# A change to a kernel

A Trainium2 kernel in raw Bass. Each change is traced through the code before it is run; then its result is given, and at the end why.

## The inputs

From the reference program:

~~~python
kernel_name = 'mk_decoder_postln_d4_seqx_r4_60b82e'
~~~

The reference program's inputs, by name, type and shape:

~~~text
x: float32 [8, 100, 256]
ctx_1024: float32 [8, 361, 256]
mask_SxS_bc0: bool [100, 100]
mask_Bx1xSxS2_ik0: int32 [8, 1, 100, 361]
L0_attn_Wq: float32 [256, 256]
L0_attn_Wk: float32 [256, 256]
L0_attn_Wv: float32 [256, 256]
L0_attn_Wo: float32 [256, 256]
L0_xattn_Wq: float32 [256, 256]
L0_xattn_bq: float32 [256]
L0_xattn_Wk: float32 [256, 256]
L0_xattn_bk: float32 [256]
L0_xattn_Wv: float32 [256, 256]
L0_xattn_bv: float32 [256]
L0_xattn_Wp: float32 [256, 256]
L0_xattn_bp: float32 [256]
L0_ffn_weight: float32 [256, 256]
L0_ffn_ln_gamma: float32 [256]
L0_ffn_ln_beta: float32 [256]
L1_attn_w_in: float32 [1024, 256]
L1_attn_w_conv: float32 [512, 1, 4]
L1_attn_w_xproj: float32 [96, 512]
L1_attn_w_dt: float32 [512, 64]
L1_attn_b_dt: float32 [512]
L1_attn_A_log: float32 [512, 16]
L1_attn_D: float32 [512]
L1_attn_w_out: float32 [256, 512]
L1_xattn_Wq: float32 [256, 1024]
L1_xattn_bq: float32 [1024]
L1_xattn_Wk: float32 [256, 1024]
L1_xattn_bk: float32 [1024]
L1_xattn_Wv: float32 [256, 1024]
L1_xattn_bv: float32 [1024]
L1_xattn_Wo: float32 [1024, 256]
L1_xattn_bo: float32 [256]
L1_ffn_wq: float32 [256, 256]
L1_ffn_wk: float32 [256, 256]
L1_ffn_wv: float32 [256, 256]
L1_ffn_wp: float32 [256, 256]
L1_ffn_wo: float32 [256, 256]
L1_ffn_ln1_g: float32 [256]
L1_ffn_ln1_b: float32 [256]
L1_ffn_ln2_g: float32 [256]
L1_ffn_ln2_b: float32 [256]
L1_ffn_sel_w: float32 [256, 32]
L1_ffn_keys: float32 [32, 256, 128]
L1_ffn_values: float32 [32, 128, 256]
L2_attn_norm_w: float32 [256]
L2_attn_Wq: float32 [256, 256]
L2_attn_Wk: float32 [256, 256]
L2_attn_Wv: float32 [256, 256]
L2_attn_Wbeta: float32 [8, 256]
L2_attn_bbeta: float32 [8]
L2_attn_Wig: float32 [8, 256]
L2_attn_big: float32 [8]
L2_attn_Wog: float32 [8, 256]
L2_attn_bog: float32 [8]
L2_attn_Wout: float32 [256, 256]
L2_attn_bout: float32 [256]
L2_xattn_Wq: float32 [256, 256]
L2_xattn_Wk: float32 [256, 256]
L2_xattn_Wv: float32 [256, 256]
L2_xattn_hist_W: float32 [256, 512]
L2_xattn_hist_b: float32 [512]
L2_xattn_hist_ln_g: float32 [512]
L2_xattn_hist_ln_b: float32 [512]
L2_xattn_ctx_W1: float32 [512, 128]
L2_xattn_ctx_b1: float32 [128]
L2_xattn_ctx_W2: float32 [128, 1]
L2_xattn_ctx_b2: float32 [1]
L2_xattn_kg_W1: float32 [512, 256]
L2_xattn_kg_b1: float32 [256]
L2_xattn_kg_ln_g: float32 [256]
L2_xattn_kg_ln_b: float32 [256]
L2_xattn_kg_W2: float32 [256, 144]
L2_xattn_kg_b2: float32 [144]
L2_xattn_proj_W: float32 [256, 256]
L2_xattn_proj_b: float32 [256]
L2_ffn_gate_w: float32 [15, 256]
L2_ffn_fc1_w: float32 [15, 512, 256]
L2_ffn_fc1_b: float32 [15, 512]
L2_ffn_geglu_mult: float32 [15, 256]
L2_ffn_fc2_w: float32 [15, 256, 256]
L2_ffn_fc2_b: float32 [15, 256]
L2_ffn_s_fc1_w: float32 [1024, 256]
L2_ffn_s_fc1_b: float32 [1024]
L2_ffn_s_geglu_mult: float32 [512]
L2_ffn_s_fc2_w: float32 [256, 512]
L2_ffn_s_fc2_b: float32 [256]
L3_attn_wqk: float32 [256, 256]
L3_attn_wov: float32 [256, 256]
L3_xattn_W_q: float32 [256, 256]
L3_xattn_W_k: float32 [256, 256]
L3_xattn_W_v: float32 [256, 256]
L3_xattn_W_o: float32 [256, 256]
L3_ffn_g_shared: float32 [256]
L3_ffn_W1_s: float32 [2, 256, 1024]
L3_ffn_b1_s: float32 [2, 1024]
L3_ffn_W2_s: float32 [2, 1024, 256]
L3_ffn_b2_s: float32 [2, 256]
L3_ffn_g_routed: float32 [256]
L3_ffn_W1_r: float32 [8, 256, 1024]
L3_ffn_b1_r: float32 [8, 1024]
L3_ffn_W2_r: float32 [8, 1024, 256]
L3_ffn_b2_r: float32 [8, 256]
L3_ffn_centroids: float32 [256, 8]
~~~

## The kernel

This version passes the check below. Parts that the changes do not touch are left out, as marked.

~~~python
from collections import namedtuple
from contextlib import ExitStack, contextmanager
import numpy as np
import concourse.bass as bass
import concourse.mybir as mybir
F32 = mybir.dt.float32
F32R = mybir.dt.float32r
I32 = mybir.dt.int32
U8 = mybir.dt.uint8
ALU = mybir.AluOpType
ACT = mybir.ActivationFunctionType
AX = mybir.AxisListType
B, S, D = 8, 100, 256
# ... lines 14 to 16 left out
TOK = B * S
# ... lines 18 to 21 left out
TURN = 4
TAP_PITCH = S + 2
# ... lines 24 to 30 left out
def turns_of(nc, n):
    if n == 1:
        yield 0
# ... lines 34 to 47 stand in the diff
    steps = 1 if bias is None else 2
    dve.wait_ge(s.y_ready, j + 1)
    dve.tensor_tensor(st.resid[:, j, :], y, x_b, ALU.add).then_inc(s.resid_ready, 1)
    if bias is not None:
# ... lines 52 to 55 left out
def norm_stats_vector(dve, st, s, j=0):
# ... lines 57 to 59 left out
def normalise_vector(dve, st, s, j=0, gain=None, shift=None):
# ... lines 61 to 71 left out
def rstd_pool(pool, st, s, j=0, eps=1e-5):
# ... lines 73 to 76 left out
def store_pool(pool, st, s, x_b, j=0):
    pool.wait_ge(s.xnew_ready, j + 1)
    pool.tensor_copy(x_b, st.xnew[:, j, :]).then_inc(s.x_stored, 1)
def turn_tensor(pe, st, s, bank, j=0):
    pe.wait_ge(s.xnew_ready, j + 1)
    for k in range(KT):
        last = pe.transpose(st.ps[:, bank, k * S:(k + 1) * S], st.xnew[:, j, k * P:(k + 1) * P], st.ident[0:S, 0:S])
    last.then_inc(s.xnew_turned, 1)
def store_scalar(act, st, s, bank, xt_b, j=0):
    act.wait_ge(s.xnew_turned, j + 1)
    act.activation(xt_b, st.ps[:, bank, 0:KT * S].rearrange("p (k t) -> p k t", k=KT), ACT.Copy)
# ... lines 88 to 90 left out
    wide = State()
    wide.ps, wide.ident, wide.minus_half, wide.xnew = st.ps, st.ident, st.minus_half, st.X
    wide.resid = sb("all_resid", [S, B, D])
    wide.stats, wide.meanvar = sb("all_stats", [S, B, 6]), sb("all_meanvar", [S, B, 2])
    wide.vareps, wide.rstd = sb("all_vareps", [S, B]), sb("all_rstd", [S, B])
# ... lines 96 to 103 left out
def attention(nc, st, name, heads, hd, cross, w, bias=None, plus_one=False, mask=None, mask_dram=None,
# ... lines 105 to 151 left out
    with ExitStack() as ctx:
# ... lines 153 to 156 left out
            norm.xnew = sb("xnew", [S, B, D])
# ... lines 158 to 174 left out
        kern_cur = sb("kern_cur", [S, per_turn, heads * 9]) if conv else None
        mask_i = sb("mask_i", [S, 2, KEYS], I32) if mask_dram is not None else None
# ... lines 177 to 194 stand in the diff
                for bank in (0, 1):
                    n = max([place[x] // 2 + 1 for x in items if place[x] % 2 == bank], default=0)
                    if n:
                        eng.wait_ge(side_copied[bank], n)
# ... lines 199 to 232 left out
            def _(pool):
# ... lines 234 to 271 left out
                for n in sorted(table):
# ... lines 273 to 278 left out
                    for x in table[n]:
# ... lines 280 to 285 left out
                        if kind == "y":
                            rstd_pool(pool, norm, s, j)
                            if inner:
                                pool.tensor_tensor(x_b(j), norm.resid[:, j, :], x_b(j), ALU.add).then_inc(s.x_summed, 1)
                        if kind == "norm" and not inner:
                            store_pool(pool, norm, s, x_b(j), j)
                    if n == -1:
                        tokens(1)
            @block.tensor
# ... lines 295 to 572 left out
def quad_attention(nc, st, name, w, bias=None, plus_one=False, rope=None, mask_dram=None):
# ... lines 574 to 579 left out
    with ExitStack() as ctx:
        def sb(n, shape, dt=F32):
            return ctx.enter_context(nc.sbuf_tensor(f"{name}_{n}", shape, dt))
# ... lines 583 to 596 left out
        mask_b = sb("mask_b", [S, 2, KEYS]) if mask_dram is not None else None
        s_sb = sb("s_sb", [S, 3, 2, KEYS]) if mask_dram is not None else None
        sems = ["vals_set", "probs_set", "shift_set", "x_biased",
                "q_ready", "q_copied", "k_ready", "k_copied", "v_ready", "v_copied",
# ... lines 601 to 607 stand in the diff
            pair_tile = lambda a: st.ps[0:S, S_BANK + 2 * a:S_BANK + 2 * a + 2, 0:KEYS]
# ... lines 609 to 665 left out
                def _(sp):
                    for j in range(B):
                        if j >= 2:
                            sp.wait_ge(s.mask_ready, j - 1)
                        sp.dma_start(mask_i[:, j % 2, :], mask_dram[j]).then_inc((s.mask_loaded0, s.mask_loaded1)[j % 2], 16)
# ... lines 671 to 990 left out
def self_heads(nc, st, name, w, bias=None, mask=None, conv=None):
    H, HD = 16, 16
    G = PER_QUAD
    T_BANK, O_BANK, SIDE = 4, 6, 7
    HALF = B // 2
    with ExitStack() as ctx:
        def sb(n, shape, dt=F32):
            return ctx.enter_context(nc.sbuf_tensor(f"{name}_{n}", shape, dt))
# ... lines 999 to 1011 left out
        sems = ["vals_set", "kept_set", "x_biased", "q_ready", "q_even_copied", "q_odd_copied", "k_ready", "k_copied", "v_ready", "v_copied",
# ... lines 1013 to 1019 stand in the diff
# ... lines 1020 to 1053 left out
                def _(sp):
                    for j in range(B):
                        if j >= 2:
                            sp.wait_ge(s.conv_ready, G * (j - 1))
                        sp.dma_start(taps[:, j % 2, :], conv.windows(j)).then_inc((s.taps_loaded0, s.taps_loaded1)[j % 2], 16)
# ... lines 1059 to 1074 left out
            def _(pe):
# ... lines 1076 to 1157 left out
                for part in range(KT):
# ... lines 1159 to 1165 stand in the diff
                            project("q", 1, part)
                    if 1 <= j <= B:
                        turn(G * j - 2)
# ... lines 1169 to 1179 left out
                    if j < B:
                        if conv:
                            convolve(G * j + 2)
                        turn(G * j)
                    if j + 1 < B:
# ... lines 1185 to 1190 stand in the diff
                        turn(G * j + 1)
# ... lines 1192 to 1348 left out
def wide_heads(nc, st, name, w, bias):
# ... lines 1350 to 1376 left out
    with ExitStack() as ctx:
        def sb(n, shape, dt=F32):
            return ctx.enter_context(nc.sbuf_tensor(f"{name}_{n}", shape, dt))
# ... lines 1380 to 1394 left out
# ... lines 1395 to 1401 stand in the diff
# ... lines 1402 to 1683 left out
def l0_ffn(nc, st, dram):
# ... lines 1685 to 1687 left out
    with ExitStack() as ctx:
        def sb(n, shape, dt=F32):
            return ctx.enter_context(nc.sbuf_tensor(f"l0f_{n}", shape, dt))
# ... lines 1691 to 1695 left out
        absmax, gmax = sb("absmax", [S, 1]), sb("gmax", [S, 4])
# ... lines 1697 to 1703 stand in the diff
                pool.wait_ge(s.mv_done, B)
# ... lines 1705 to 1710 left out
            def _(pe):
                pe.wait_ge(s.ones_set, 1)
                pe.wait_ge(s.wabs_ready, 1)
                pe.matmul(st.ps[:, 0, 0:1], ones[:], wabs[:], start=True, stop=True).then_inc(s.wsum_ready, 1)
            @block.vector
            def _(dve):
# ... lines 1717 to 1747 left out
                dve.wait_ge(s.g_step, 2)
                dve.tensor_scalar(gmax[:, 2:3], gmax[:, 1:2], QB, None, ALU.mult).then_inc(s.g_step, 1)
                dve.wait_ge(s.g_step, 3)
                dve.tensor_scalar(xq[:], xq[:], gmax[:, 2:3], QB - EPS, ALU.mult, ALU.min).then_inc(s.xq_done, 1)
# ... lines 1752 to 1758 stand in the diff
                    rstd_pool(pool, wide, s, j)
# ... lines 1760 to 1773 left out
            def _(act):
                for j in range(B):
                    act.wait_ge(s.xq_turned, j + 1)
                    act.activation(xqT[:, j], st.ps[:, j, 0:KT * S].rearrange("p (k t) -> p k t", k=KT), ACT.Copy).then_inc(s.xqT_ready, 1)
                for j in range(B):
                    store_scalar(act, wide, s, j, st.XT[:, :, j, :], j)
# ... lines 1780 to 1788 left out
def l1_attn(nc, st, dram):
# ... lines 1790 to 1799 left out
    with ExitStack() as ctx:
        def sb(n, shape, dt=F32):
            return ctx.enter_context(nc.sbuf_tensor(f"l1a_{n}", shape, dt))
# ... lines 1803 to 1806 left out
        with ExitStack() as ctx2:
            def sb2(n, shape, dt=F32):
                return ctx2.enter_context(nc.sbuf_tensor(f"l1a_{n}", shape, dt))
            hpad = sb2("hpad", [P, M, B, pad + S])
            vraw, ev, lg = (sb2(n, [P, M, TOK]) for n in ("vraw", "ev", "lg"))
# ... lines 1812 to 1823 stand in the diff
# ... lines 1824 to 1905 left out
        with ExitStack() as ctx2:
            def sb2(n, shape):
                return ctx2.enter_context(nc.sbuf_tensor(f"l1a_{n}", shape, F32))
# ... lines 1909 to 1922 left out
# ... lines 1923 to 1929 stand in the diff
                    i, m = divmod(rest, M)
                    return j, i, m, n // M
                def wait_rows(eng, g):
                    eng.wait_ge(rows_loaded[g % RING], 16 * (g // RING + 1))
# ... lines 1934 to 2010 left out
                def _(pe):
                    for n in range(steps):
                        j, i, m, g = step(n)
                        pe.wait_ge(*((s.zc_pool, pool_before(n) + 1) if on_pool(n) else (s.zc_dve, dve_before(n) + 1)))
                        if j == 1 and i == 0:
# ... lines 2016 to 2022 stand in the diff
                    rstd_pool(pool, wide, s, j)
            @block.tensor
            def _(pe):
                for j in range(B):
                    for k in range(M):
                        last = pe.matmul(st.ps[0:S, j, 0:D], gate[:, k, j * S:(j + 1) * S], w_out[:, k, :], start=(k == 0), stop=(k == M - 1))
                    last.then_inc(s.y_ready, 1)
                for j in range(B):
                    turn_tensor(pe, wide, s, j, j)
            @block.scalar
            def _(act):
                for j in range(B):
                    store_scalar(act, wide, s, j, st.XT[:, :, j, :], j)
            @block.vector
            def _(dve):
                all_norms_vector(dve, wide, s, lambda j: norm_sum_vector(dve, wide, s, st.ps[0:S, j, 0:D], st.X[:, j, :], None, j))
GATE_SEMS = ["logits_ready", "score_ready", "score_step", "top_ready", "picked_ready", "left_ready", "gate_step",
             "gate_ready", "gate_turned", "gateT_stored", "first_loaded"]
class Gate:
    def __init__(self, nc, ctx, name, experts, top, ones_in_front, ones_behind, turns_per_gate=1):
        def sb(n, shape):
            return ctx.enter_context(nc.sbuf_tensor(f"{name}_{n}", shape, F32))
# ... lines 2045 to 2047 left out
        self.scores = sb("scores", [S, B, experts + self.marks])
# ... lines 2049 to 2053 left out
        self.dram = nc.dram_tensor(f"{name}_gates", (self.width, turns_per_gate, TOK), F32).ap()
# ... lines 2055 to 2089 left out
    def __init__(self, nc, ctx, name, unit_cols, dram_w):
        self.cols, self.dram = unit_cols, dram_w
        self.slots = [ctx.enter_context(nc.sbuf_tensor(f"{name}_landing{i}", [P, unit_cols], F32)) for i in range(2)]
# ... lines 2093 to 2095 left out
def experts(nc, st, name, kind, units, weights_in, gate, gate_row, inputs, b2):
# ... lines 2097 to 2105 left out
    with ExitStack() as ctx:
        def sb(n, shape, dt=F32):
            return ctx.enter_context(nc.sbuf_tensor(f"{name}_{n}", shape, dt))
# ... lines 2109 to 2116 left out
        hg_high, hg_low = sb("hg_high", [P, 2, TOK]), sb("hg_low", [P, 2, TOK])
# ... lines 2118 to 2124 stand in the diff
                return part[sl][:, k * up * P + m * P:k * up * P + (m + 1) * P]
# ... lines 2126 to 2170 left out
                def _(pool):
                    for n, (_, x) in enumerate(inputs[1:], 1):
                        pool.wait_ge(s.x_cut, n + 1)
                        pool.wait_ge(s.x_split, n)
                        pool.tensor_tensor(x_low[n][:].bitcast(F32R), x, x_high[n][:], ALU.subtract).then_inc(s.x_split, 1)
# ... lines 2176 to 2261 left out
            def _(dve):
# ... lines 2263 to 2299 left out
                run(dve, body)
                dve.wait_ge(s.y_done, 2 * units)
                for m in range(2):
                    dve.tensor_copy(halves(yT, m), st.ps[:, 2 * m:2 * m + 2, 0:HALF]).then_inc(s.y_copied, 1)
def experts_tail(nc, st, name):
# ... lines 2305 to 2311 stand in the diff
                    rstd_pool(pool, wide, s, j)
            @block.tensor
            def _(pe):
                for j in range(B):
                    for m in range(KT):
                        last = pe.transpose(st.ps[0:S, j, m * P:(m + 1) * P], y[:, m, j, :], st.ident)
                    last.then_inc(s.y_ready, 1)
                for j in range(B):
                    turn_tensor(pe, wide, s, j, j)
            @block.scalar
            def _(act):
                for j in range(B):
                    store_scalar(act, wide, s, j, st.XT[:, :, j, :], j)
            @block.vector
            def _(dve):
                all_norms_vector(dve, wide, s, lambda j: norm_sum_vector(dve, wide, s, st.ps[0:S, j, 0:D], st.X[:, j, :], None, j))
def l2_ffn(nc, st, dram):
    E, TOP, EPS = 15, 3, 1e-20
    with ExitStack() as ctx:
        sb = lambda n, shape: ctx.enter_context(nc.sbuf_tensor(f"l2f_{n}", shape, F32))
        st.yT = sb("yT", [P, KT, TOK])
# ... lines 2333 to 2339 stand in the diff
            @block.gpsimd
            def _(pool):
                gate.pool_marks(pool, s)
            @block.tensor
            def _(pe):
                gate.tensor_logits(pe, st, s, st.XT, st.w["f8gate"].rearrange("p (k e) -> p k e", k=KT))
                gate.tensor_turn(pe, st, s)
            @block.scalar
            def _(act):
                act.wait_ge(s.score_step, 2)
                act.activation(raw[:], raw[:], ACT.Exp).then_inc(s.exp_done, 1)
                gate.scalar_store(act, st, s)
# ... lines 2352 to 2377 left out
def l3_ffn(nc, st, dram):
    E, TOP, EPS = 8, 2, float(np.finfo(np.float32).eps)
    with ExitStack() as ctx:
        sb = lambda n, shape: ctx.enter_context(nc.sbuf_tensor(f"l3f_{n}", shape, F32))
        st.yT = sb("yT", [P, KT, TOK])
# ... lines 2383 to 2389 stand in the diff
            @block.gpsimd
            def _(pool):
                gate.pool_marks(pool, s)
            @block.tensor
            def _(pe):
                gate.tensor_logits(pe, st, s, st.XT, st.w["f11gate"].rearrange("p (k e) -> p k e", k=KT))
                gate.tensor_turn(pe, st, s)
            @block.scalar
            def _(act):
                act.wait_ge(s.logits_ready, 1)
                act.wait_ge(s.marks_set, 1)
                act.activation(gate.scores[:, :, 0:E], gate.logits(st), ACT.Sigmoid).then_inc(s.score_ready, 1)
                gate.scalar_store(act, st, s)
            @block.vector
            def _(dve):
                out, scores, left = gate.vector_pick(dve, s)
# ... lines 2406 to 2408 left out
                dve.tensor_tensor(out, scores, left, ALU.subtract).then_inc(s.gate_step, 1)
                dve.wait_ge(s.gate_step, 3)
                dve.tensor_tensor(out, out, gate.wide(gate.rtotal), ALU.mult).then_inc(s.gate_ready, 1)
# ... lines 2412 to 2418 stand in the diff
                        pool.wait_ge(s.sq_ready, j + 1)
                        pool.tensor_scalar(ms[:, j:j + 1], ss[:, j:j + 1], 1.0 / D, EPS, ALU.mult, ALU.add).then_inc(s.ms_ready, 1)
                        pool.wait_ge(s.ms_ready, j + 1)
                        pool.tensor_tensor(rrms[:, j:j + 1], ms[:, j:j + 1], st.minus_half[0:S, :], ALU.pow).then_inc(s.rms_ready, 1)
                @block.tensor
                def _(pe):
                    for j in range(B):
                        pe.wait_ge(s.xn_ready, j + 1)
                        for k in range(KT):
                            last = pe.transpose(st.ps[:, j, k * S:(k + 1) * S], xn[:, j, k * P:(k + 1) * P], st.ident[0:S, 0:S])
                        last.then_inc(s.xn_turned, 1)
# ... lines 2430 to 2438 left out
                def _(dve):
# ... lines 2440 to 2442 left out
                    for j in range(B):
                        x_b = st.X[:, j, :]
                        dve.wait_ge(s.rms_ready, j + 1)
                        dve.tensor_scalar(xn[:, j, :], x_b, rrms[:, j:j + 1], None, ALU.mult).then_inc(s.xn_ready, 1)
                        dve.wait_ge(s.xn_ready, j + 1)
                        dve.tensor_tensor(x_b, x_b, x_b, ALU.add).then_inc(s.twice_done, 1)
        flat = lambda t: t[:].rearrange("p k b t -> p k (b t)")
        experts(nc, st, "l3f", "gelu", 40, landing, gate,
                lambda i, sl: i, [(0, flat(xs)), (8, flat(xr))], st.w["f11b2"])
        experts_tail(nc, st, "l3f")
def l1_ffn(nc, st, dram):
    E, TOP, H = 32, 4, 16
    REL = 2 * S - 1
# ... lines 2456 to 2460 left out
    with ExitStack() as ctx:
        sb = lambda n, shape: ctx.enter_context(nc.sbuf_tensor(f"l1f_{n}", shape, F32))
        st.yT = sb("yT", [P, KT, TOK])
        x2T = sb("x2T", [P, KT, B, S])
        with ExitStack() as ctx2:
            sb2 = lambda n, shape: ctx2.enter_context(nc.sbuf_tensor(f"l1f_{n}", shape, F32))
            x1T = sb2("x1T", [P, KT, B, S])
            with ExitStack() as ctx3:
# ... lines 2469 to 2473 left out
# ... lines 2474 to 2480 stand in the diff
                            for j in range(B):
                                rstd_pool(pool, wide, s, j)
                        @block.vector
                        def _(dve):
                            for j in range(B + NORM_LAG):
                                if j < B:
                                    norm_stats_vector(dve, wide, s, j)
                                if j >= NORM_LAG:
                                    normalise_vector(dve, wide, s, j - NORM_LAG, st.w["f5g1"][0:S, :], st.w["f5s1"][0:S, :])
# ... lines 2490 to 2505 left out
                        def _(act):
                            act.wait_ge(s.p_ready, 1)
                            act.activation(pT[:], st.ps[:, 0:KT, 0:REL], ACT.Copy).then_inc(s.p_done, 1)
                            for j in range(B):
                                act.wait_ge(s.xnew_turned, j + 1)
                                act.activation(x1T[:, :, j, :], tile(j), ACT.Copy).then_inc(s.x1_stored, 1)
                            for j in range(B):
# ... lines 2513 to 2519 stand in the diff
                        eng.wait_ge(s.bd_ready, n + 1)
                        if j >= 2:
                            eng.wait_ge((s.bd_stored0, s.bd_stored1)[j % 2], 32 * (j // 2))
# ... lines 2523 to 2536 left out
                    def _(dve):
                        for n in range(0, TURN * pairs, 2):
                            copy_bd(dve, n)
# ... lines 2540 to 2552 left out
                    def _(act):
                        for n in range(1, TURN * pairs, 2):
                            copy_bd(act, n)
# ... lines 2556 to 2570 left out
            w = weights(st, "f5")
# ... lines 2572 to 2578 stand in the diff
            @block.gpsimd
            def _(pool):
                gate.pool_marks(pool, s)
            @block.tensor
            def _(pe):
                gate.tensor_logits(pe, st, s, x2T, st.w["f5sel"].rearrange("p (k e) -> p k e", k=KT))
                gate.tensor_turn(pe, st, s)
            @block.scalar
            def _(act):
                act.wait_ge(s.logits_ready, 1)
                act.wait_ge(s.marks_set, 1)
                act.activation(gate.scores[:, :, 0:E], gate.logits(st), ACT.Sigmoid).then_inc(s.score_ready, 1)
                gate.scalar_store(act, st, s)
            @block.vector
            def _(dve):
                out, scores, left = gate.vector_pick(dve, s)
                dve.tensor_tensor(out, scores, left, ALU.subtract).then_inc(s.gate_ready, 1)
# ... lines 2596 to 2598 left out
def l2_attn(nc, st, dram):
# ... lines 2600 to 2608 left out
    with ExitStack() as ctx:
        def sb(n, shape):
            return ctx.enter_context(nc.sbuf_tensor(f"l2a_{n}", shape, F32))
# ... lines 2612 to 2615 left out
        vg = sb("vg", [S, TURN, VG])
# ... lines 2617 to 2630 stand in the diff
            @block.gpsimd
# ... lines 2632 to 2767 left out
def l2_xattn(nc, st, dram):
# ... lines 2769 to 2778 left out
    with ExitStack() as ctx:
        sb = lambda n, shape, dt=F32: ctx.enter_context(nc.sbuf_tensor(f"l2x_{n}", shape, dt))
        keep, mask_add = sb("keep", [S, S]), sb("mask_add", [S, S])
        with ExitStack() as ctx2:
# ... lines 2783 to 2790 left out
            hist_rows = sb2("hist_rows", [P, 3 * C])
# ... lines 2792 to 2798 stand in the diff
                    sp.wait_ge(s.zeros_set, 1)
                    sp.dma_start(scratch.rearrange("b l -> (b l)").rearrange("(p n) -> p n", p=ZERO_ROWS), zeros[:]).then_inc(s.zeros_stored, 16)
                    sp.wait_ge(s.zeros_stored, 16)
                    sp.wait_ge(s.hist_rows_loaded, 16)
                @block.gpsimd
                def _(pool):
                    pool.memset(zeros[:], 0.0).then_inc(s.zeros_set, 1)
                    pool.memset(hmv[:], 1.0).then_inc(s.buffers_set, 1)
                    pool.memset(pcol[:], 0.0).then_inc(s.buffers_set, 1)
            sems = ["cur_ready", "eh_ready", "eh_biased", "stats_done", "mv_done", "var_done", "hrstd_done", "eh_step", "eh_normed", "eh_done",
# ... lines 2809 to 2813 left out
# ... lines 2814 to 2820 stand in the diff
                def _(pool):
                    for j in js:
                        pool.tensor_copy(ctx_cur[:, j], st.ctxT[:, turn * TURN + j, :, :]).then_inc(s.cur_ready, 1)
# ... lines 2824 to 2931 left out
# ... lines 2932 to 2938 stand in the diff
                    sp.dma_start(m_u8[:], dram["self_mask"]).then_inc(s.mask_loaded, 16)
                    sp.wait_ge(s.kern8_done, 1)
                    sp.dma_start(tap_rows, kern8[:].rearrange("b h (c r) -> b (h c) r", r=3)).then_inc(s.taps_stored, 16)
                    sp.wait_ge(s.taps_stored, 16)
                @block.gpsimd
                def _(pool):
                    pool.wait_ge(s.kp_step, 3)
                    pool.tensor_scalar(kvar[:], kmv[:, 1:2], EPS, None, ALU.add).then_inc(s.kvar_done, 1)
                    pool.wait_ge(s.kvar_done, 1)
                    pool.tensor_tensor(krstd[:], kvar[:], st.minus_half[0:B, :], ALU.pow).then_inc(s.krstd_done, 1)
# ... lines 2949 to 3048 left out
    keys, values = a["L1_ffn_keys"], a["L1_ffn_values"]
    first = tile_rows(np.concatenate([keys[0::2], keys[1::2]], -1))
# ... lines 3051 to 3135 left out
def program(nc, dram, out, stages):
    plan = pack_plan()
    st = State()
    with ExitStack() as ctx:
        def sb(n, shape, dt=F32):
            return ctx.enter_context(nc.sbuf_tensor(n, shape, dt))
        st.X = sb("X", [S, B, D])
        st.XT = sb("XT", [P, KT, B, S])
        st.ctxT = sb("ctxT", [P, B, KT, KEYS])
        st.ps = ctx.enter_context(nc.psum_tensor("ps", [P, 8, BANK], F32))
        st.resid, st.xnew = sb("resid", [S, TURN, D]), sb("xnew", [S, TURN, D])
        st.stats, st.meanvar = sb("stats", [S, TURN, 6]), sb("meanvar", [S, TURN, 2])
        st.vareps, st.rstd = sb("vareps", [S, TURN]), sb("rstd", [S, TURN])
        st.minus_half = sb("minus_half", [P, 1])
        st.tables = sb("tables_sb", [P, sum(n for _, n in TABLES)])
        ends = np.cumsum([n for _, n in TABLES])
        st.ident, st.causal, st.causal_high, heads16, heads64, st.quarter16, st.minus_quarter16 = (st.tables[:, int(end) - n:int(end)] for (_, n), end in zip(TABLES, ends))
        st.head_mask = {16: heads16, 64: heads64}
        st.w = {}
        size = [max([sum(n for _, n, _ in plan[i]) for i in stages if i % 2 == r] + [1]) for r in range(2)]
        region = [sb(f"weights{r}", [P, size[r]]) for r in range(2)]
        packs = {}
        for i in stages:
            at = 0
            for n, c, _ in plan[i]:
                st.w[n] = region[i % 2][:, at:at + c]
# ... lines 3162 to 3196 stand in the diff
def l0_attn(nc, st, dram):
    self_heads(nc, st, "l0a", weights(st, "a0"), mask=st.causal_high[0:S, :])
def l0_xattn(nc, st, dram):
# ... lines 3200 to 3204 left out
def l3_xattn(nc, st, dram):
    view = lambda n: st.w[n].rearrange("p (k n) -> p k n", k=KT)
    rope = Rotation(cos=st.w["a10cos"], sin=st.w["a10sin"], q=view("a10rq"), swap=st.w["a10swap"])
# ... lines 3208 to 3214 stand in the diff
    return {"q": bq, "k": st.w[prefix + "bk"], "v": st.w[prefix + "bv"], "o": st.w[prefix + "bo"]}
def l3_attn(nc, st, dram):
    attention(nc, st, "l3a", 1, 256, False, weights(st, "a9"), mask=st.causal[0:S, :], per_turn=B)
STAGES = {0: l0_attn, 1: l0_xattn, 2: l0_ffn, 3: l1_attn, 4: l1_xattn, 5: l1_ffn, 6: l2_attn, 7: l2_xattn, 8: l2_ffn, 9: l3_attn, 10: l3_xattn, 11: l3_ffn}
def build(nc, arrays, stages=range(12)):
    dram = {n: nc.dram_tensor(n, v.shape, mybir.dt.from_np(v.dtype), kind="ExternalInput").ap() for n, v in arrays.items()}
# ... lines 3221 to 3229 left out
~~~

## The check

Each version is built for the chip and then run in the instruction-level simulator with its race detector on. The run must end, and the outputs must be finite and agree with the reference within bounds. A version can fail by a data race, a semaphore race, a deadlock, NaN or inf, wrong values, a read of memory that it has not written, or a refusal by the build. The simulator fills memory that was never written with NaN and refuses most reads of bytes that still belong to an earlier tile. The race detector takes semaphore waits and drains, with what follows from them, as order. Queue order serves between TensorE's matmuls and transposes, except in the row-tile case below; on another engine it does not order a compute instruction's write after an earlier compute instruction's read, whatever the distance. It also counts as data races, when nothing orders them, two engines on one PSUM bank and 32-partition quadrant, reads included; two matmuls from different row tiles of one tiling mode into one bank and quadrant; and two Pool instructions in which different Q7 cores both read or both write the same 16 partitions, the cores being counted from each operand's start partition. A wait on an engine's compute instruction covers its earlier compute instructions. Most reads of SBUF or PSUM bytes last written under another tensor's name are refused, padding included.

## Change 1, to the kernel above

~~~diff
--- before.py
+++ after.py
@@ -34,14 +34,37 @@
     else:
         with nc.Fori(0, n) as turn:
             yield turn
+SET = 70
+class SemaphoreSets:
+    def __init__(self, nc):
+        free = [nc.alloc_semaphore(name=f"set{i}") for i in range(2 * SET)]
+        self.numbers = [[h.num for h in free[i * SET:(i + 1) * SET]] for i in range(2)]
+        for h in free:
+            nc.release_semaphore(h)
+        self.turn = 0
+        self.used = [0, 0]
+    def zero(self, nc, i):
+        if self.used[i]:
+            first = self.numbers[i][0]
+            nc.gpsimd.sem_clear(range(first, first + self.used[i]))
+            self.used[i] = 0
+SETS = []
 @contextmanager
-def stage_sems(nc, names):
+def stage_sems(nc, names, looped=False):
+    sets = SETS[-1]
+    mine, other = sets.turn, 1 - sets.turn
+    if not looped:
+        sets.zero(nc, other)
+    assert len(names) <= SET, len(names)
     with ExitStack() as ctx:
-        handles = {n: ctx.enter_context(nc.semaphore(n)) for n in names}
+        handles = {n: ctx.enter_context(nc.semaphore(n, num=sets.numbers[mine][i])) for i, n in enumerate(names)}
         yield namedtuple("Semaphores", handles)(**handles)
-        for h in handles.values():
-            nc.gpsimd.sem_clear(h)
-        nc.all_engine_barrier()
+    sets.used[mine] = len(names)
+    if looped:
+        sets.zero(nc, mine)
+        nc.all_engine_barrier(sem_only=True)
+    else:
+        sets.turn = other
 NORM_SEMS = ["y_ready", "resid_ready", "stats_ready", "meanvar_ready", "vareps_ready", "rstd_ready",
              "xnew_ready", "xnew_turned", "x_stored", "affine_step"]
 def norm_sum_vector(dve, st, s, y, x_b, bias, j=0):
@@ -177,18 +200,19 @@
         mask_b = sb("mask_b", [S, 2, KEYS]) if mask_dram is not None else None
         rq_sb = sb("rq_sb", [P, 2, nf, S]) if rope else None
         rk_sb = sb("rk_sb", [P, 2, nf, nk]) if rope else None
-        with stage_sems(nc, ["buffers_cleared"]) as s, nc.Block() as block:
+        with stage_sems(nc, ["buffers_cleared"]) as s, nc.Block(no_gpsimd_drain=True) as block:
             @block.gpsimd
             def _(pool):
                 pool.memset(probs[:], 0.0).then_inc(s.buffers_cleared, 1)
                 pool.memset(vals[:], 0.0).then_inc(s.buffers_cleared, 1)
                 if conv:
                     pool.memset(sm[:], 0.0).then_inc(s.buffers_cleared, 1)
+                pool.wait_ge(s.buffers_cleared, 3 if conv else 2)
         sems = ["xcur_ready", "ctx_ready", "kern_ready", "side_ready", "side_copied0", "side_copied1", "q_rotated", "k_rotated", "rope_step",
                 "q_spread", "scores_ready", "masked_ready", "max_ready", "exp_done", "probs_turned", "probsT_ready", "values_done",
                 "rsum_ready", "rinv_ready", "o_ready", "mask_loaded", "mask_ready", "bd_loaded", "first_tap", "tap_done", "sm_ready",
                 "pool_tap", "rows_dve", "summed", "x_summed", "bias_added"]
-        with turns_of(nc, B // per_turn) as turn, stage_sems(nc, sems + NORM_SEMS) as s, nc.Block() as block:
+        with turns_of(nc, B // per_turn) as turn, stage_sems(nc, sems + NORM_SEMS, looped=B > per_turn) as s, nc.Block(no_gpsimd_drain=True) as block:
             batch = lambda j: turn * per_turn + j
             side_copied = [s.side_copied0, s.side_copied1]
             def wait_copied(eng, items):
@@ -601,7 +625,7 @@
                 "scores_ready", "max_ready", "exp_done", "turned", "even_copied", "odd_copied", "values_done",
                 "sums_ready", "inv_ready", "inv_widened", "inv_spread", "inv_copied", "o_ready", "y_added",
                 "rk_ready", "rk_copied", "rope_step", "rq_ready", "q_cos", "q_sin", "q_sum", "mask_loaded0", "mask_loaded1", "mask_ready", "masked_ready"]
-        with stage_sems(nc, sems + NORM_SEMS) as s, nc.Block() as block:
+        with stage_sems(nc, sems + NORM_SEMS) as s, nc.Block(no_gpsimd_drain=True) as block:
             x_b = lambda j: st.X[:, j, :]
             head = lambda n, r: 8 * (n % QUADS // 2) + 2 * r + n % 2
             score_bank = lambda r: st.ps[0:S, S_BANK + r, 0:KEYS]
@@ -1013,7 +1037,7 @@
                 "scores_ready", "masked_ready", "exp_done", "turned", "even_copied", "odd_copied", "values_done",
                 "inv_ready", "inv_widened", "inv_spread", "inv_copied", "o_ready", "y_added",
                 "kept_ready", "conv_ready", "taps_loaded0", "taps_loaded1"]
-        with stage_sems(nc, sems + NORM_SEMS) as s, nc.Block() as block:
+        with stage_sems(nc, sems + NORM_SEMS) as s, nc.Block(no_gpsimd_drain=True) as block:
             x_b = lambda j: st.X[:, j, :]
             head = lambda r, n: 8 * (n // 2) + 2 * r + n % 2
             score_bank = lambda r: st.ps[0:S, r, 0:G * S].rearrange("q (n k) -> q n k", n=G)
@@ -1159,7 +1183,7 @@
                     project("q", 0, part)
                 project("v", 0, 0)
                 for j in range(B + 2):
-                    if j < B:
+                    if j == 0 or conv and j < B:
                         scores(j)
                     if j == 0:
                         for part in range(KT):
@@ -1185,6 +1209,8 @@
                         on_the_side("v", j + 1)
                     if j < KT:
                         on_the_side("k", 1, j)
+                    if not conv and j + 1 < B:
+                        scores(j + 1)
                     if j < B:
                         if conv:
                             convolve(G * j + 3)
@@ -1395,7 +1421,7 @@
         sems = ["probs_set", "bias_made", "bias_ready", "x_biased", "q_ready", "q_copied", "k_ready", "k_copied", "v_ready", "v_copied",
                 "scores_ready", "max_ready", "exp_done", "turned", "even_copied", "odd_copied", "values_done", "o_copied",
                 "inv_ready", "inv_widened", "inv_spread", "o_ready", "y_added", "spare_set", "k_high_set", "k_low_set", "v_high_set", "v_low_set", "x_high_set", "x_low_set"]
-        with stage_sems(nc, sems + NORM_SEMS) as s, nc.Block() as block:
+        with stage_sems(nc, sems + NORM_SEMS) as s, nc.Block(no_gpsimd_drain=True) as block:
             x_b = lambda j: st.X[:, j, :]
             pair_tile = st.ps[0:S, 0:2, 0:KEYS]
             turned_tile = lambda i: st.ps[0:KROWS, T_BANK + i, 0:T * S]
@@ -1697,7 +1723,7 @@
         xqT = sb("xqT", [P, B, KT, S])
         with stage_sems(nc, ["ones_set", "wabs_ready", "wsum_ready", "beta_step", "stats_done", "mv_done",
                              "vareps_done", "rstd_done", "norm_done", "affine_done", "absmax_ready", "gmax_ready",
-                             "g_step", "xq_done", "wq_step"]) as s, nc.Block() as block:
+                             "g_step", "xq_done", "wq_step"]) as s, nc.Block(no_gpsimd_drain=True) as block:
             @block.gpsimd
             def _(pool):
                 pool.memset(ones[:], 1.0).then_inc(s.ones_set, 1)
@@ -1752,7 +1778,7 @@
                 dve.wait_ge(s.xq_done, 1)
                 dve.tensor_scalar(xq[:], xq[:], -QB + EPS, None, ALU.max).then_inc(s.xq_done, 1)
         wide = all_batches(nc, ctx, st, "l0f")
-        with stage_sems(nc, ["xq_turned", "xqT_ready"] + NORM_SEMS) as s, nc.Block() as block:
+        with stage_sems(nc, ["xq_turned", "xqT_ready"] + NORM_SEMS) as s, nc.Block(no_gpsimd_drain=True) as block:
             @block.gpsimd
             def _(pool):
                 for j in range(B):
@@ -1812,12 +1838,13 @@
             er = sb2("er", [P, M, TOK])
             with stage_sems(nc, ["hpad_zero", "proj_ready", "hs_raw", "gate_done", "conv_step", "hs_done", "xdbl_ready",
                                  "xdbl_done", "dt_ready", "v_done", "abs_done", "exp_done", "log_done", "sp_step",
-                                 "delta_done", "a_done", "a_negative"]) as s, nc.Block() as block:
+                                 "delta_done", "a_done", "a_negative"]) as s, nc.Block(no_gpsimd_drain=True) as block:
                 @block.gpsimd
                 def _(pool):
                     pool.memset(hpad[:], 0.0).then_inc(s.hpad_zero, 1)
                     pool.wait_ge(s.a_done, 1)
                     pool.tensor_scalar(st.w["m_alog"], st.w["m_alog"], -1.0, None, ALU.mult).then_inc(s.a_negative, 1)
+                    pool.wait_ge(s.a_negative, 1)
                 @block.tensor
                 def _(pe):
                     for m in range(2 * M):
@@ -1923,7 +1950,7 @@
             z = lambda n: z_sb[:, pool_before(n) % 2, :] if on_pool(n) else st.ps[:, 6 + dve_before(n) % 2, 0:HALF]
             row_sems = [f"rows_loaded{r}" for r in range(RING)]
             with stage_sems(nc, ["rows_stored", "dx_ready", "da_ready", "da_reset", "dbx_ready", "scan_done",
-                                 "zc_dve", "zc_pool", "sum_done", "skip_done", "tile_done"] + row_sems) as s, nc.Block() as block:
+                                 "zc_dve", "zc_pool", "sum_done", "skip_done", "tile_done"] + row_sems) as s, nc.Block(no_gpsimd_drain=True) as block:
                 rows_loaded = [s.rows_loaded0, s.rows_loaded1, s.rows_loaded2, s.rows_loaded3]
                 def step(n):
                     j, rest = divmod(n, per_half)
@@ -2016,7 +2043,7 @@
                             pe.wait_ge(s.skip_done, m + 1)
                         pe.matmul(y_bank(m), st.ident, zc[:, n % DONE, :], start=(i == 0), stop=(i == NS - 1)).then_inc(s.sum_done, 1)
         wide = all_batches(nc, ctx, st, "l1a")
-        with stage_sems(nc, NORM_SEMS) as s, nc.Block() as block:
+        with stage_sems(nc, NORM_SEMS) as s, nc.Block(no_gpsimd_drain=True) as block:
             @block.gpsimd
             def _(pool):
                 for j in range(B):
@@ -2118,7 +2145,7 @@
         sems = ["gates_stored", "weights_loaded0", "weights_loaded1", "gates_loaded0", "gates_loaded1", "biases_copied", "w1_cut", "w2_cut",
                 "w1_split", "w2_split", "x_cut", "x_split", "g_ready", "h_ready", "gelu_done", "prod_done", "hg_gated", "hg_cut", "hg_ready",
                 "y_done", "y_copied"]
-        with stage_sems(nc, sems) as s, nc.Block() as block:
+        with stage_sems(nc, sems) as s, nc.Block(no_gpsimd_drain=True) as block:
             weights_loaded, gates_loaded = [s.weights_loaded0, s.weights_loaded1], [s.gates_loaded0, s.gates_loaded1]
             gate_rows = gate.dram.rearrange("e r t -> (e r) t").rearrange("(u g) t -> u g t", g=n_gates)
             def w1(part, sl, k, m):
@@ -2305,7 +2332,7 @@
     with ExitStack() as ctx:
         wide = all_batches(nc, ctx, st, name)
         y = st.yT[:].rearrange("p m (b t) -> p m b t", b=B)
-        with stage_sems(nc, NORM_SEMS) as s, nc.Block() as block:
+        with stage_sems(nc, NORM_SEMS) as s, nc.Block(no_gpsimd_drain=True) as block:
             @block.gpsimd
             def _(pool):
                 for j in range(B):
@@ -2333,7 +2360,7 @@
         raw, expsum, rexpsum = sb("raw", [S, B, E]), sb("expsum", [S, B]), sb("rexpsum", [S, B])
         gate = Gate(nc, ctx, "l2f", E, TOP, 0, 2)
         landing = Landing(nc, ctx, "l2f", KT * 4 * P + 2 * D + 6, dram["l2_ffn_units"])
-        with stage_sems(nc, GATE_SEMS + ["marks_set", "exp_done"]) as s, nc.Block() as block:
+        with stage_sems(nc, GATE_SEMS + ["marks_set", "exp_done"]) as s, nc.Block(no_gpsimd_drain=True) as block:
             @block.sync
             def _(sp):
                 landing.sync_first(sp, s)
@@ -2383,7 +2410,7 @@
         xs, xr = sb("xs", [P, KT, B, S]), sb("xr", [P, KT, B, S])
         gate = Gate(nc, ctx, "l3f", E, TOP, 2, 0, turns_per_gate=2)
         landing = Landing(nc, ctx, "l3f", KT * 2 * P + 2 * D + 2, dram["l3_ffn_units"])
-        with stage_sems(nc, GATE_SEMS + ["marks_set"]) as s, nc.Block() as block:
+        with stage_sems(nc, GATE_SEMS + ["marks_set"]) as s, nc.Block(no_gpsimd_drain=True) as block:
             @block.sync
             def _(sp):
                 landing.sync_first(sp, s)
@@ -2412,7 +2439,7 @@
         with ExitStack() as ctx2:
             sb2 = lambda n, shape: ctx2.enter_context(nc.sbuf_tensor(f"l3f_{n}", shape, F32))
             xn, ss, ms, rrms = sb2("xn", [S, B, D]), sb2("ss", [S, B]), sb2("ms", [S, B]), sb2("rrms", [S, B])
-            with stage_sems(nc, ["sq_ready", "ms_ready", "rms_ready", "xn_ready", "xn_turned", "xs_done", "twice_done"]) as s, nc.Block() as block:
+            with stage_sems(nc, ["sq_ready", "ms_ready", "rms_ready", "xn_ready", "xn_turned", "xs_done", "twice_done"]) as s, nc.Block(no_gpsimd_drain=True) as block:
                 @block.gpsimd
                 def _(pool):
                     for j in range(B):
@@ -2474,7 +2501,7 @@
                 with ExitStack() as ctx4:
                     wide = all_batches(nc, ctx4, st, "l1f_first")
                     wide.resid, wide.xnew = st.X, wide.resid
-                    with stage_sems(nc, NORM_SEMS + ["p_ready", "p_done", "x1_stored", "q_ready", "q_copied"]) as s, nc.Block() as block:
+                    with stage_sems(nc, NORM_SEMS + ["p_ready", "p_done", "x1_stored", "q_ready", "q_copied"]) as s, nc.Block(no_gpsimd_drain=True) as block:
                         tile = lambda j: st.ps[:, j, 0:KT * S].rearrange("p (k t) -> p k t", k=KT)
                         @block.gpsimd
                         def _(pool):
@@ -2513,7 +2540,7 @@
                                 act.wait_ge(s.q_ready, j + 1)
                                 act.activation(q1[:, j], tile(j), ACT.Copy, scale=0.25).then_inc(s.q_copied, 1)
                 with nc.Fori(0, B // TURN) as turn, stage_sems(nc, ["q_spread", "bd_ready", "bd_copied0", "bd_copied1", "bd_stored0",
-                                                                    "bd_stored1"]) as s, nc.Block() as block:
+                                                                    "bd_stored1"], looped=True) as s, nc.Block() as block:
                     pairs = H // 2
                     def copy_bd(eng, n):
                         j, g = divmod(n, pairs)
@@ -2572,7 +2599,7 @@
             attention(nc, st, "l1f", H, 16, False, w, xT=x1T, inner=InnerNorm(st.w["f5g2"][0:S, :], st.w["f5s2"][0:S, :], x2T), bd=skewed, per_turn=B)
         gate = Gate(nc, ctx, "l1f", E, TOP, 0, 0)
         landing = Landing(nc, ctx, "l1f", KT * 2 * P + 2 * D, dram["l1_ffn_units"])
-        with stage_sems(nc, GATE_SEMS + ["marks_set"]) as s, nc.Block() as block:
+        with stage_sems(nc, GATE_SEMS + ["marks_set"]) as s, nc.Block(no_gpsimd_drain=True) as block:
             @block.sync
             def _(sp):
                 landing.sync_first(sp, s)
@@ -2617,14 +2644,14 @@
         beta_pad = sb("beta_pad", [P, TURN, S])
         entries, decay = sb("entries", [S, TURN, H, S]), sb("decay", [S, TURN, H, S])
         o_sb, oT = sb("o_sb", [S, TURN, D]), sb("oT", [P, TURN, KT, S])
-        with stage_sems(nc, ["first_zero"]) as s, nc.Block() as block:
+        with stage_sems(nc, ["first_zero"]) as s, nc.Block(no_gpsimd_drain=True) as block:
             @block.gpsimd
             def _(pool):
                 pool.memset(beta_pad[:], 0.0).then_inc(s.first_zero, 1)
         sems = ["sq_ready", "ms_ready", "rms_ready", "h_ready", "h_turned", "hT_ready", "vg_ready", "qk_ready", "rqk_ready",
                 "vg_done", "gates_done", "qk_done", "rope_step", "rotated", "q_spread", "beta_turned", "beta_done", "f_ready",
                 "entries_ready", "decay_ready", "scores_ready", "weighed_ready", "heads_done", "o_ready", "o_turned", "oT_ready"]
-        with nc.Fori(0, B // TURN) as turn, stage_sems(nc, sems + NORM_SEMS) as s, nc.Block() as block:
+        with nc.Fori(0, B // TURN) as turn, stage_sems(nc, sems + NORM_SEMS, looped=True) as s, nc.Block() as block:
             x_b = lambda j: st.X[:, turn * TURN + j, :]
             tiles = lambda bank, n: st.ps[:, bank, 0:n * S].rearrange("p (m t) -> p m t", m=n)
             wide = lambda t, n: t.unsqueeze(1).to_broadcast([P, n, S])
@@ -2792,7 +2819,7 @@
             ZERO_ROWS = 100
             zeros = sb2("zeros", [ZERO_ROWS, B * LINE // ZERO_ROWS])
             hb, hg, hs = (hist_rows[:, i * C:(i + 1) * C] for i in range(3))
-            with stage_sems(nc, ["buffers_set", "hist_rows_loaded", "zeros_set", "zeros_stored"]) as s, nc.Block() as block:
+            with stage_sems(nc, ["buffers_set", "hist_rows_loaded", "zeros_set", "zeros_stored"]) as s, nc.Block(no_gpsimd_drain=True) as block:
                 @block.sync
                 def _(sp):
                     sp.dma_start(hist_rows[:], dram["hist_rows"]).then_inc(s.hist_rows_loaded, 16)
@@ -2814,7 +2841,7 @@
             steps = [(pair, t) for pair in pairs for t in range(NT)]
             tiles = [(j, t) for pair, t in steps for j in pair]
             turns = [(c, j) for pair in pairs for c in range(CT) for j in pair]
-            with nc.Fori(0, B // TURN) as turn, stage_sems(nc, sems) as s, nc.Block() as block:
+            with nc.Fori(0, B // TURN) as turn, stage_sems(nc, sems, looped=True) as s, nc.Block() as block:
                 bank = lambda j, i: 2 * j + i % 2
                 part = lambda j, t: eh[0:rows[t], j, t, :]
                 @block.gpsimd
@@ -2932,7 +2959,7 @@
             m_u8 = ctx2.enter_context(nc.sbuf_tensor("l2x_m_u8", [S, 2, S], U8))
             sems = ["k1_ready", "kp_step", "kvar_done", "krstd_done", "kp_normed", "kp_done", "kp_turned", "kpT_done", "k2_ready", "kern_step",
                     "kern_exp", "kern8_done", "taps_stored", "mask_loaded", "rows_loaded", "keep_done"]
-            with stage_sems(nc, sems) as s, nc.Block() as block:
+            with stage_sems(nc, sems) as s, nc.Block(no_gpsimd_drain=True) as block:
                 @block.sync
                 def _(sp):
                     sp.dma_start(net_rows[:], dram["kernel_net_rows"]).then_inc(s.rows_loaded, 16)
@@ -3162,35 +3189,38 @@
                 at += c
             packs[i] = region[i % 2][:, 0:at]
         start_loaded = ctx.enter_context(nc.semaphore("start_loaded"))
+        ctx_loaded = ctx.enter_context(nc.semaphore("ctx_loaded"))
         half_set = ctx.enter_context(nc.semaphore("half_set"))
         pack_loaded = {i: ctx.enter_context(nc.semaphore(f"pack{i}_loaded")) for i in packs}
-        x_out = ctx.enter_context(nc.semaphore("x_out"))
-        with nc.Block() as block:
+        st.x_out, st.out = ctx.enter_context(nc.semaphore("x_out")), out
+        SETS.append(SemaphoreSets(nc))
+        with nc.Block(no_gpsimd_drain=True) as block:
             @block.sync
             def _(sp):
+                sp.dma_start(st.XT[:], dram["x_features"]).then_inc(start_loaded, 16)
+                sp.dma_start(packs[stages[0]], dram[f"pack{stages[0]}"]).then_inc(pack_loaded[stages[0]], 16)
+                sp.dma_start(st.tables[:], dram["tables"]).then_inc(start_loaded, 16)
                 sp.dma_start(st.X[:], dram["x_tokens"]).then_inc(start_loaded, 16)
-                sp.dma_start(st.XT[:], dram["x_features"]).then_inc(start_loaded, 16)
-                sp.dma_start(st.tables[:], dram["tables"]).then_inc(start_loaded, 16)
-                sp.dma_start(packs[stages[0]], dram[f"pack{stages[0]}"]).then_inc(pack_loaded[stages[0]], 16)
-                sp.dma_start(st.ctxT[:], dram["ctx_features"]).then_inc(start_loaded, 16)
-                sp.wait_ge(start_loaded, 64)
+                sp.dma_start(st.ctxT[:], dram["ctx_features"]).then_inc(ctx_loaded, 16)
+                sp.wait_ge(start_loaded, 48)
             @block.gpsimd
             def _(pool):
                 pool.memset(st.minus_half[:], -0.5).then_inc(half_set, 1)
         for n, i in enumerate(stages):
-            with nc.Block() as block:
-                @block.sync
-                def _(sp, n=n, i=i):
-                    if n + 1 < len(stages):
-                        nxt = stages[n + 1]
-                        sp.dma_start(packs[nxt], dram[f"pack{nxt}"]).then_inc(pack_loaded[nxt], 16)
-                    sp.wait_ge(pack_loaded[i], 16)
+            if n + 1 < len(stages):
+                nxt = stages[n + 1]
+                nc.sync.dma_start(packs[nxt], dram[f"pack{nxt}"]).then_inc(pack_loaded[nxt], 16)
+            for eng in (nc.tensor, nc.vector, nc.scalar, nc.gpsimd):
+                eng.wait_ge(pack_loaded[i], 16)
+                if n == min(1, len(stages) - 1):
+                    eng.wait_ge(ctx_loaded, 16)
+                if n == 0:
+                    eng.wait_ge(half_set, 1)
             STAGES[i](nc, st, dram)
-        with nc.Block() as block:
-            @block.sync
-            def _(sp):
-                sp.dma_start(out.rearrange("b t d -> t b d"), st.X[:]).then_inc(x_out, 16)
-                sp.wait_ge(x_out, 16)
+        for j in range(B):
+            nc.sync.dma_start(out[j], st.X[:, j, :]).then_inc(st.x_out, 16)
+        nc.sync.wait_ge(st.x_out, 16 * B)
+        SETS.pop()
 def weights(st, prefix):
     view = lambda n: st.w[prefix + n].rearrange("p (k n) -> p k n", k=KT) if prefix + n in st.w else None
     return Attention(q=view("q"), k=view("k"), v=view("v"), o=st.w[prefix + "o"].rearrange("p (m n) -> p m n", n=D))
@@ -3208,7 +3238,7 @@
     quad_attention(nc, st, "l3x", weights(st, "a10"), rope=rope, mask_dram=dram["key_mask"])
 def scaled_query_bias(nc, st, prefix, scale):
     bq = st.w[prefix + "bq"]
-    with stage_sems(nc, ["bias_scaled"]) as s, nc.Block() as block:
+    with stage_sems(nc, ["bias_scaled"]) as s, nc.Block(no_gpsimd_drain=True) as block:
         @block.vector
         def _(dve):
             dve.tensor_scalar(bq, bq, scale, None, ALU.mult).then_inc(s.bias_scaled, 1)
~~~

### Trace

1. The hunks, in order.
- `stage_sems`: semaphore numbers come from two sets of 70. A plain stage clears the other set on GpSimd at entry and flips `turn`, with no clear and no barrier at exit. A looped stage clears its own set at exit, then `all_engine_barrier(sem_only=True)`.
- Most stage blocks become `nc.Block(no_gpsimd_drain=True)`.
- `attention`: `pool.wait_ge(s.buffers_cleared, ...)` added after the memsets of `probs`, `vals`, `sm`; `looped=B > per_turn`.
- `self_heads`: without `conv`, `scores(j + 1)` is issued in trip j; score banks `r` of `st.ps`.
- `l1_attn`: `pool.wait_ge(s.a_negative, 1)` added after the write of `m_alog`.
- The `Fori` stages of `l1_ffn`, `l2_attn`, `l2_xattn`: `looped=True`, plain `nc.Block()` kept.
- `l2_attn` first block: `no_gpsimd_drain=True` around `pool.memset(beta_pad[:], 0.0)`, semaphore `first_zero`, no wait added.
- `program`: `ctx_loaded` split from `start_loaded` (64 becomes 48); pack loads and waits move outside blocks; `half_set` waited on; eight output DMAs, `x_out` to 128.

2. Do the sets fit? The Trainium skill, "Trainium Kernel Development and Optimization", gives 256 semaphores per core. The count is 140 for the sets, 12 pack semaphores, and `start_loaded`, `ctx_loaded`, `half_set`, `x_out`: 156. The number the runtime reserves is not printed. The longest visible list, `attention`, has 31 + 10 = 41 names, under 70. `range(first, first + used)` assumes consecutive numbers, which the allocator decides in unseen code.

3. Does the set rotation clear every semaphore before reuse? Start: `turn` 0, `used` [0, 0].
- Stage A, plain: set 0, nothing to clear, `used[0]` set, `turn` 1.
- Stage B, plain: clears set 0 at entry, uses set 1, `turn` 0.
- Stage C, plain: clears set 1, uses set 0, which was cleared during B.
- Stage L, looped, after a plain stage P on set 0: uses set 1, which P cleared at entry; clears set 1 each trip; `turn` stays 1 and `used[0]` stays set.
- Next plain stage: clears set 0, uses set 1. Every set starts at zero.
The clear sits on the GpSimd queue after the previous block's end and before the end of the current block, so other engines meet the cleared set one block boundary later.

4. What does `no_gpsimd_drain=True` take away? By its name, the block end no longer drains Pool. Off TensorE the check counts only semaphore waits and drains as order, and a wait on an engine's compute instruction covers its earlier compute instructions. So the last Pool instruction of each such block needs an explicit drain, or a wait on it or on a later Pool compute instruction, or its accesses stay unordered with the next block. The diff adds such waits for `buffers_cleared` and `a_negative` inside the block, and for `half_set` after it. Most of the remaining blocks are tested below.

5. `l2_attn`, first block. It holds one instruction:
`pool.memset(beta_pad[:], 0.0).then_inc(s.first_zero, 1)`
The diff prints the whole block, and the next line is `sems = [...]`. No `wait_ge(s.first_zero, ...)` follows. The name `s` is then rebound to a tuple built from `sems + NORM_SEMS`, which has no `first_zero`, so no later line can wait on it by that handle. Before the change the drain of `nc.Block()` and `nc.all_engine_barrier()` closed this memset; both are gone.

6. Is the memset covered through a later Pool instruction? The looped stage opens with `@block.gpsimd`, and its names include `ms_ready` and `rms_ready`. The body, lines 2632 to 2767, is left out. A chain from `rms_ready` through `h_ready`, `hT_ready`, `gates_done` to `beta_turned` and `beta_done` would cover the memset, if Pool increments the first of these and `beta_pad` is touched only after it. In `l3_ffn` Pool increments semaphores of those names. That race is possible but not shown. The clear of `first_zero` comes at entry of the next plain stage, after two trips that each end in a plain `nc.Block()` drain, so the increment is ordered before the clear.

7. `l2_xattn`, first block. Pool runs three memsets:
`zeros` with `zeros_set`, then `hmv` and `pcol` with `buffers_set`.
The sync side waits `zeros_set` ≥ 1, `zeros_stored` ≥ 16 and `hist_rows_loaded` ≥ 16. The wait on `zeros_set` covers the first memset only. The line after the `pcol` memset is `sems = [...]`, so nothing waits for `buffers_set` to reach 2. The writes of `hmv` and `pcol` leave the block unordered.

8. Are they covered in the next stage? Pool's first instructions there are `pool.tensor_copy(ctx_cur[:, j], ...).then_inc(s.cur_ready, 1)`. An engine that waits on `cur_ready`, directly or through `eh_ready`, `stats_done`, `mv_done`, is ordered after both memsets. The first accesses to `hmv` and `pcol` lie in lines 2824 to 2931, left out. An access on Pool itself without such a wait would be unordered, since off TensorE the check counts only semaphore waits and drains as order. The clear of `buffers_set` follows the drained loop.

9. `attention` main block, now without the drain. The last Pool write is `store_pool`: `pool.tensor_copy(x_b, st.xnew[:, j, :]).then_inc(s.x_stored, 1)`. With `per_turn=B` the stage is plain, j runs 0 to 7 and `x_stored` reaches 8. The hunks add no wait on `x_stored`. For `l3_attn` the next plain stage opens with `sem_clear` of that set on GpSimd, right behind the block end, and then reads `st.X`. Unless lines 234 to 572 already wait for 8, the eighth increment is unordered with the clear, and so is the write of `st.X[:, 7, :]` with its readers unless a later Pool instruction is waited on first. The printed Pool loop ends on `if n == -1: tokens(1)` with no final wait; other engines' bodies are left out. With `inner` (stage 5) the same question stands for `x_summed` and the `st.X` update read after it. For a looped call, `sets.zero(nc, mine)` follows the undrained block directly.

10. Blocks that close. In the `rstd_pool` blocks the last Pool result feeds `normalise_vector` through `rstd_ready`, by name. In `experts`, `x_split` feeds the matmuls. In `l3_ffn`, `dve.wait_ge(s.rms_ready, j + 1)` reaches 8 at j = 7. `marks_set` is waited on by `act.wait_ge(s.marks_set, 1)` in two of three gate blocks; the third block's vector body is left out.

11. `program`. `start_loaded` receives XT, tables and X: 3 × 16 = 48, matching the wait. All four engines wait `ctx_loaded` at n = 1, before the first cross stage. The load of pack n + 1 overwrites the region of stage n − 1 and is issued on sync after that stage's last block end, which orders every reader except an undrained Pool. The output DMAs read `st.X` after `experts_tail`, where `wide.xnew` is `st.X` and `normalise_vector` writes it; 8 × 16 = 128 matches.

12. `scores` move. Calls without `conv`: trip 0 issues scores(0) and scores(1), trip 3 issues scores(4), trip 6 scores(7), trip 7 none. Each batch is issued once, in order, so increment counts hold. With `conv` the order is as before. Whether scores(j + 1) waits for its banks to be read and for `k` half 1 is in lines 1076 to 1157, left out; `on_the_side("k", 1, j)` ends at j = 1, before scores(4).

13. Weighing. Counts, set rotation and load waits close. Steps 5 and 7 show Pool writes leaving undrained blocks with no wait, but later Pool semaphores may cover them. Step 9 shows trailing Pool writes of `st.X` with no printed wait, first met in the stage 5 `attention` or earlier in the unseen norm tails. There the GpSimd clear of the old set comes at the entry of the next stage, ahead of any read of `st.X`, so an increment unordered with the clear would be met first; whether the check takes the clear to follow Pool's own earlier increments is left open here. If it does, the SBUF write remains, unless a later Pool semaphore covers it. The forecast is failure by a data race on a trailing Pool write, with a semaphore race second and a pass possible if the unseen lines hold the waits.

Verdict before the run: it fails with a data race (chance of passing: 42 in 100).

### Result

The version failed with a semaphore race.

~~~text
SemaphoreRace: Pool (I-13417) clears semaphore 215:x_summed from 8 to 0 but is not ordered after these increments of it, which may then land after it:
  Pool (I-11944) (incremented it to 8)
~~~

## Why change 1 failed

Another version passed the same check. Against the failing version (the hunks that bear on the fault; 5 others are left out):

~~~diff
--- before.py
+++ after.py
@@ -311,8 +311,12 @@
                             rstd_pool(pool, norm, s, j)
                             if inner:
                                 pool.tensor_tensor(x_b(j), norm.resid[:, j, :], x_b(j), ALU.add).then_inc(s.x_summed, 1)
+                                if j == per_turn - 1:
+                                    pool.wait_ge(s.x_summed, j + 1)
                         if kind == "norm" and not inner:
                             store_pool(pool, norm, s, x_b(j), j)
+                            if j == per_turn - 1:
+                                pool.wait_ge(s.x_stored, per_turn)
                     if n == -1:
                         tokens(1)
             @block.tensor
~~~

`l1_ffn` calls `attention(..., inner=InnerNorm(...), per_turn=B)`, so `looped=B > per_turn` is false and the stage is plain. Pool runs `pool.tensor_tensor(x_b(j), norm.resid[:, j, :], x_b(j), ALU.add).then_inc(s.x_summed, 1)` for j = 0 to 7, and I-11944 is the increment to 8. The block ends with `no_gpsimd_drain=True` and, by the message, no wait covers that increment. The next plain `stage_sems` calls `sets.zero(nc, other)`, and its `nc.gpsimd.sem_clear(range(...))`, likely I-13417, sets `x_summed` from 8 to 0.

The rule comes from the message: a clear must be ordered after every earlier increment of its semaphore, and sharing the Pool queue does not give that order to a compute instruction's increment. In the original kernel the same add and a GpSimd clear also stood, protected by the Pool drain at the end of plain `nc.Block()`.

The repair adds `pool.wait_ge(s.x_summed, j + 1)` at `j == per_turn - 1`, a wait for 8, and the same for `x_stored`. This is a cure: Pool holds until the add completes, which also orders the write of `st.X`.

A chip could be harmed too (not run): the Trainium skill, "PSUM — Partial Sum Buffer", states that a sequencer instruction waits for earlier instructions to be dispatched, not completed, so a late increment could leave 1 for the set's next user; it counts "sem ops" among these.

The trace in hindsight. Step 9 reached the place: "the same question stands for `x_summed`". Step 13 then saw that "an increment unordered with the clear would be met first" and still ranked the data race above it. It left open that queue order protects the clear. The check's terms take semaphore waits and drains as order and name queue order as serving between TensorE's matmuls and transposes, except in the row-tile case, and `sets.zero(nc, other)` stands before the next block's first instruction. That puts the semaphore race first.

Step 9's "the printed Pool loop ends ... with no final wait" held; the `x_stored` case it raised is repaired in the passing version too. Five hunks of the passing version are left out, so whether the `beta_pad`, `hmv` and `pcol` memsets of steps 5 and 7 needed a wait stays open. Step 2's counts 156 and 41 recount correctly, but `attention` does not have the longest visible list: `quad_attention` has 35 + 10 = 45 names, still under 70.

To carry over. When a change removes the Pool drain from a block and clears the stage's semaphores on GpSimd afterwards, check that each semaphore Pool increments is waited on up to its final count, or covered by a wait on a later Pool compute instruction or by an explicit drain, before the clear. Where the next stage is plain and clears that set at its entry, as here, an uncovered last increment can meet the clear before any reader meets the data.
